# A change to a kernel

A Trainium2 kernel in raw Bass. Each change is traced through the code before it is run; then its result is given, and at the end why.

## The inputs

From the reference program:

~~~python
kernel_name = 'mk_xattn_ffn_d1_seqx_r8_7d802f'
~~~

The reference program's inputs, by name, type and shape:

~~~text
x: float32 [8, 56, 128]
ctx_768: float32 [8, 1500, 96]
L0_xattn_Wq: float32 [128, 512]
L0_xattn_Wk: float32 [96, 512]
L0_xattn_Wv: float32 [96, 512]
L0_xattn_Wout: float32 [512, 128]
L0_xattn_bout: float32 [128]
L0_ffn_clip_x: float32 [1]
L0_ffn_clip_down: float32 [1]
L0_ffn_w_gate: float32 [352, 128]
L0_ffn_w_up: float32 [352, 128]
L0_ffn_w_down: float32 [128, 352]
~~~

## The kernel

This version passes the check below. Parts that the changes do not touch are left out, as marked.

~~~python
import concourse.bass as bass
from concourse import mybir
from contextlib import ExitStack
F32 = mybir.dt.float32
F32R = mybir.dt.float32r
BF16 = mybir.dt.bfloat16
I8 = mybir.dt.int8
ACT = mybir.ActivationFunctionType
ALU = mybir.AluOpType
AX = mybir.AxisListType
B, S, D = 8, 56, 128
M, C = 1500, 96
H, DH = 8, 64
F = 352
KT = 125
T = M // KT
HQ = H * S
G = 4
GQ = HQ // G
MC = 500
NM = M // MC
CHUNKS = G * NM
PAIRS = B // 2
TOK = 2 * S
ALLTOK = B * S
LAG = 3
LO_POOL = tuple(range(0, T, 2))
LO_DVE = tuple(range(1, T, 2))
HALF_T = T // 2
THIRD_T = T // 3
FIRST_CHUNK_PLAN = (0, 0, 1, 0, 1, 2, 2, 2, 2, 2)
FULL_HEADS = 2
LOOP_QUERIES = ((4, 5), (6,), (7,))
HP = H // 2
RING = 4
SCALE = DH ** -0.5
EPS = 1e-5
QMAX = 127.0
CTX_ROWS = (slice(0, 112), slice(112, KT))
PACKED = [(g, j) for g in range(2) for j in range(3)]
HALVES = [slice(0, ALLTOK // 2), slice(ALLTOK // 2, ALLTOK)]
FT = [(0, 128), (128, 128), (256, 96)]
def chunks_at(b, t):
    if t >= T - 2:
        return [(b + 2, t - (T - 2))] if b + 2 < B else []
    if b + 1 >= B:
        return []
    if b == 0:
        return [(1, c) for c in range(sum(FIRST_CHUNK_PLAN[:t]), sum(FIRST_CHUNK_PLAN[:t + 1]))]
    if b == B - 2:
        return [(b + 1, c) for c in ((2, 3) if t == 0 else (t + 3,) if t + 3 < CHUNKS else ())]
    return [(b + 1, t + 2)]
def lo_before(n, tiles):
    return len(tiles) * (n // T) + sum(t < n % T for t in tiles)
def program(nc, x_d, ctxT_d, ctx_d, wqkT_d, wvT_d, wout_d, misc_d, wg_d, wu_d, wd_d, out_d):
    stack = ExitStack()
    with stack:
        def sb(name, shape, dt=F32):
            return stack.enter_context(nc.sbuf_tensor(name, shape, dt))
        def ps(name, cols=512, dt=F32):
            return stack.enter_context(nc.psum_tensor(name, [128, cols], dt))
        def sem(name):
            return stack.enter_context(nc.semaphore(name))
        ident = sb("ident", [128, 128])
        ident16 = sb("ident16", [128, 128], BF16)
        wqkT = sb("wqkT", [2 * DH, HP, D + C])
# ... lines 67 to 86 left out
        stats2, mv2 = sb("stats2", [TOK, 6]), sb("mv2", [TOK, 2])
        veps2, rstd2, nt2 = sb("veps2", [TOK, 1]), sb("rstd2", [TOK, 1]), sb("nt2", [TOK, 1])
        late_stats, late_mv = sb("late_stats", [TOK, 6]), sb("late_mv", [TOK, 2])
        shift2 = sb("shift2", [TOK, 1])
        late_veps, late_rstd, late_nt = sb("late_veps", [TOK, 1]), sb("late_rstd", [TOK, 1]), sb("late_nt", [TOK, 1])
        late_x, late_max = sb("late_x", [TOK, D]), sb("late_max", [TOK, 1])
        q_hi = sb("q_hi", [C + 1, B, HQ], F32R)
# ... lines 94 to 102 left out
        e_full = sb("e_full", [KT, RING, HQ])
# ... lines 104 to 130 left out
        hs = sb("hs", [128, 3])
        h8 = sb("h8", [128, 3, ALLTOK], I8)
        hq = sb("hq", [128, 3, ALLTOK], BF16)
        x1T, y = sb("x1T", [D, ALLTOK]), sb("y", [D, ALLTOK])
        warm = sb("warm", [1, 2])
        filler = sb("filler", [128, 1], BF16)
        q_full = [buf[0:C, j, TOK:ALLTOK] for buf in (silu, hh) for j in range(3)]
        p_sw = ps("p_sw", 2 * 512)
        p_m = ps("p_m", NM * 512)
        p_n = ps("p_n", NM * 512)
        p_s = [p_sw[:, 512 * i:512 * i + 512] for i in range(2)]
        p_mb = [p_m[:, 512 * i:512 * i + 512] for i in range(NM)]
        p_nb = [p_n[:, 512 * i:512 * i + 512] for i in range(NM)]
        p_o, p_x = p_nb[0:2], p_nb[2]
        q_banks = [p_s[1], p_s[0], p_mb[0], p_mb[1], p_o[1], p_mb[2], p_mb[1], p_o[1]]
        qk_banks = [p_s, p_nb[0:2], p_s, p_s]
        first_q = [bank[0:C, 2 * TOK * k:2 * TOK * (k + 1)] for bank in (p_x, p_s[1]) for k in range(2)]
        g0_banks = [p_x, p_o[1]]
        g_banks = [None, p_x, p_s[1]]
        u0_banks = [p_mb[0], p_s[0]]
        u2_banks = [p_mb[2], p_o[0]]
        u_banks = p_mb
        xh_banks = [p_o[0], p_s[1]]
        y_banks = [p_o[0], p_o[1]]
        names = """
            x0_loaded x_loaded vo_loaded misc_loaded ffn_loaded filler_made warm_made ident_made consts_made ones_made minus_made minus_copied
            ln_step ln0_step pow_made xn_made xn3_made xnT_made xnT_copied wqk_made wqk_copied wvo_made wvo_copied clip_exp clip_step
            first_q_made first_q_hi_made first_q_full_made ctxT0_hi_made ctxT0_rest_made ctxT1_hi_made first_ctxT_lo_made first_ctx_hi_made
            first_q_lo_made first_max_made xn0_made shift_made xb_made q_made q_hi_made q_full_made q_lo_made last_q_lo_made row_made ctxT_hi_made ctxT_lo_made ctx_hi_made ctx_lo_made
            max_scored chunk_max_made max_made scored exp_made lo_made lo_dve_made pv_done norm_step attn_made last_attn_made
            projected x1_made x1_kept ln2_step veps2_made pow2_made x_centred xh_made inverted inv_second inv_third late_x_made last_centred shift2_made late_projected late_kept late_step late_veps_made late_pow late_xh_made
            w_step w_quantised sig_spread wT_made wT_copied
            xhT_made x1T_made x1T_copied xmax3_step xmax_step xmax_spread xscale_made x8_made x_quantised
            gate_made up_made up2_made silu_made h_made last_h_made h_step hmax_ready hmax_spread hs_made
            h8_made h1_quantised h_quantised y_made y_step out_stored""".split()
        sems = {n: sem(n) for n in names}
        s = type("Sems", (), sems)
        qk_loaded = [sem(f"qk_loaded{k}") for k in range(3)]
# ... lines 169 to 173 left out
        block = stack.enter_context(nc.Block())
        def pair0(tile, heads):
            return tile[0:C, 0:2, heads.start * S:heads.stop * S].rearrange("p b (h i) -> p h b i", i=S)
        def by_batch(bank):
            return bank.rearrange("p (h b i) -> p h b i", b=2, i=S)
        def key_piece(k):
            return slice(k * MC, (k + 1) * MC)
        def wait_ctxT_hi(eng, b, k):
            if b == 0 and k == 0:
                eng.wait_ge(s.ctxT0_hi_made, 1)
            elif b == 0:
                eng.wait_ge(s.ctxT0_rest_made, k)
            elif b == 1:
                eng.wait_ge(s.ctxT1_hi_made, k + 1)
            else:
                eng.wait_ge(s.ctxT_hi_made, NM * (b - 2) + k + 1)
        def wait_ctxT_lo(eng, b):
            if b == 0:
                eng.wait_ge(s.first_ctxT_lo_made, NM)
            else:
                eng.wait_ge(s.ctxT_lo_made, NM * b)
        def wait_ctxT_in(eng, b):
            if b % 2:
                eng.wait_ge(ctxT_loaded[1], 16 * (b // 2 + 1))
            else:
                eng.wait_ge(ctxT_loaded[0], 16 * (b // 2))
        @block.sync
        def _(sp):
            def load_ctxT(b):
                sp.dma_start(ctxT_in[b % 2][:, :], ctxT_d[b, :, :]).then_inc(ctxT_loaded[b % 2], 16)
            def load_ctx(b):
                for rows in CTX_ROWS:
                    sp.dma_start(ctx_in[b % 2][rows, :, :].rearrange("k t c -> k (t c)"), ctx_d[b, rows, :])\
                        .then_inc(ctx_loaded[b % 2], 16)
            def move_max(b, g):
                sp.wait_ge(s.max_made, G * (b - 1) + g + 1)
                sp.dma_start(q_hi[C:C + 1, b, g * GQ:(g + 1) * GQ].bitcast(F32),
                             maxima[b % 2][:, g:g + 1]).then_inc(max_moved[b % 2], 16)
            sp.dma_start(x_in[:, 0, :], x_d[:, 0, :]).then_inc(s.x0_loaded, 16)
            for j in range(2):
                sp.dma_start(wqkT[:, j, :], wqkT_d[:, j, :]).then_inc(qk_loaded[j], 16)
            for k in range(NM):
                sp.dma_start(ctxT_in[0][:, key_piece(k)], ctxT_d[0, :, key_piece(k)]).then_inc(first_ctxT_loaded[k], 16)
            sp.dma_start(wqkT[:, 2:HP, :], wqkT_d[:, 2:HP, :]).then_inc(qk_loaded[2], 16)
            sp.wait_ge(first_ctxT_loaded[1], 16)
            load_ctxT(1)
            load_ctx(0)
            sp.wait_ge(s.minus_made, 1)
            for p in range(1, 3):
                sp.dma_start(ctxT_hi[p][C:C + 1, :].bitcast(F32), ctxT_hi[0][C:C + 1, :].bitcast(F32)).then_inc(s.minus_copied, 16)
            for g in range(G - 2):
                sp.wait_ge(s.first_max_made, g + 1)
                sp.dma_start(q_hi[C:C + 1, 0, g * GQ:(g + 1) * GQ].bitcast(F32), maxima[0][:, g:g + 1])\
                    .then_inc(max_moved[0], 16)
            wait_ctxT_lo(sp, 0)
            load_ctx(1)
            load_ctxT(2)
            sp.dma_start(wvT[:, :, :], wvT_d).then_inc(s.vo_loaded, 16)
            sp.dma_start(wout[:, :, :], wout_d).then_inc(s.vo_loaded, 16)
            sp.dma_start(misc[:, :], misc_d).then_inc(s.misc_loaded, 16)
            sp.dma_start(wg[:, 0:2, :], wg_d[0:256, :].rearrange("(t p) h -> p t h", p=128)).then_inc(s.ffn_loaded, 16)
            sp.dma_start(wg[0:96, 2, :], wg_d[256:F, :]).then_inc(s.ffn_loaded, 16)
            sp.dma_start(wu[:, 0:2, :], wu_d[0:256, :].rearrange("(t p) h -> p t h", p=128)).then_inc(s.ffn_loaded, 16)
            sp.dma_start(wu[0:96, 2, :], wu_d[256:F, :]).then_inc(s.ffn_loaded, 16)
            sp.dma_start(wd[:, :], wd_d).then_inc(s.ffn_loaded, 16)
            for b in range(B - 1):
                for g in range(G):
                    move_max(b + 1, g)
                if b + 2 < B:
                    sp.wait_ge(s.ctx_lo_made, 3 * (b + 1))
                    load_ctx(b + 2)
                if b + 3 < B:
                    wait_ctxT_lo(sp, b + 1)
                    load_ctxT(b + 3)
            sp.wait_ge(s.y_step, 2)
            sp.dma_start(out_d[:, HALVES[0]], y[:, HALVES[0]]).then_inc(s.out_stored, 16)
            sp.wait_ge(s.out_stored, 32)
        @block.gpsimd
        def _(pool):
# ... lines 253 to 270 left out
            pool.wait_ge(s.pow_made, 2)
            three = slice(1, PAIRS)
            pool.tensor_tensor(nt[:, three], rstd[:, three], rstd[:, three], ALU.mult).then_inc(s.pow_made, 1)
            pool.wait_ge(s.pow_made, 3)
            pool.tensor_tensor(nt[:, three], nt[:, three], veps[:, three], ALU.mult).then_inc(s.pow_made, 1)
            pool.wait_ge(s.pow_made, 4)
            pool.tensor_scalar(nt[:, three], nt[:, three], 3.0, None, ALU.subtract).then_inc(s.pow_made, 1)
            pool.wait_ge(s.pow_made, 5)
            pool.tensor_tensor(rstd[:, three], nt[:, three], rstd[:, three], ALU.mult).then_inc(s.pow_made, 1)
            pool.wait_ge(s.pow_made, 6)
            pool.tensor_tensor(nt[:, three], minus_mean[:, three], rstd[:, three], ALU.mult).then_inc(s.shift_made, 1)
            pool.wait_ge(s.shift_made, 1)
            pool.tensor_scalar(xn[:, 3, :], x_in[:, 3, :], mv[:, 3, 0:1], rstd[:, 3:4], ALU.subtract, ALU.mult).then_inc(s.xn3_made, 1)
            pool.wait_ge(s.ctxT0_hi_made, 1)
            pool.wait_ge(s.ctxT0_rest_made, 2)
            for k in range(NM):
                pool.tensor_tensor(ctxT_lo[0][:, key_piece(k)], ctxT_in[0][:, key_piece(k)], ctxT_hi[0][0:C, key_piece(k)],
                                   ALU.subtract).then_inc(s.first_ctxT_lo_made, 1)
            pool.wait_ge(s.first_q_full_made, 3)
            def split_first_q_lo(b):
                pool.tensor_tensor(q_lo[:, b, :], e_full[0:C, b, :], q_hi[0:C, b, :], ALU.subtract)\
                    .then_inc(s.first_q_lo_made, 1)
                pool.wait_ge(s.first_q_lo_made, b + 1)
            split_first_q_lo(0)
            pool.wait_ge(ctx_loaded[0], 32)
            pool.tensor_copy(ctx_hi[0][:, :, 0:C], ctx_in[0][:, :, :]).then_inc(s.first_ctx_hi_made, 1)
            pool.wait_ge(s.first_ctx_hi_made, 1)
            def split_q_lo(h):
                pool.wait_ge(s.q_full_made, h + 1)
                pool.tensor_tensor(q_lo[:, 2:B, h * S:(h + 1) * S],
                                   q_full[h].rearrange("p (b i) -> p b i", i=S),
                                   q_hi[0:C, 2:B, h * S:(h + 1) * S], ALU.subtract).then_inc(s.q_lo_made, 1)
                pool.wait_ge(s.q_lo_made, h + 1)
            def split_ctxT_lo(b, k):
                wait_ctxT_hi(pool, b, k)
                if k == 0 and b >= 2:
                    pool.wait_ge(s.scored, T * (b - 1))
                pool.tensor_tensor(ctxT_lo[b % 2][:, key_piece(k)], ctxT_in[b % 2][:, key_piece(k)],
                                   ctxT_hi[b % 3][0:C, key_piece(k)], ALU.subtract).then_inc(s.ctxT_lo_made, 1)
                pool.wait_ge(s.ctxT_lo_made, NM * (b - 1) + k + 1)
            def split_ctx_lo(b, k):
                if b:
                    pool.wait_ge(s.ctx_hi_made, 2 * (b - 1) + (1 if k == 0 else 2))
                if k == 0 and b >= 2:
                    pool.wait_ge(s.pv_done, T * (b - 1))
                tiles = slice(k * THIRD_T, (k + 1) * THIRD_T)
                pool.tensor_tensor(ctx_lo[b % 2][:, tiles, :], ctx_in[b % 2][:, tiles, :], ctx_hi[b % 2][:, tiles, 0:C],
                                   ALU.subtract).then_inc(s.ctx_lo_made, 1)
                pool.wait_ge(s.ctx_lo_made, 3 * b + k + 1)
# ... lines 320 to 375 left out
            pool.tensor_scalar(late_nt[:, :], late_rstd[:, :], late_rstd[:, :], late_veps[:, :], ALU.mult, ALU.mult)\
                .then_inc(s.late_pow, 1)
            pool.wait_ge(s.veps2_made, PAIRS - 1)
            pool.tensor_tensor(rstd2[:, :], veps2[:, :], minus_half[:, 0:1], ALU.pow).then_inc(s.pow2_made, 1)
            pool.wait_ge(s.silu_made, 3)
            pool.wait_ge(s.up2_made, 1)
            pool.tensor_tensor(hh[0:96, 2, HALVES[1]], silu[0:96, 2, HALVES[1]], up2[:, HALVES[1]], ALU.mult)\
                .then_inc(s.last_h_made, 1)
        @block.scalar
        def _(act):
            act.wait_ge(s.warm_made, 1)
            act.activation(warm[:, :], warm[:, :], ACT.Exp)
            act.dma_start(x_in[:, 1:PAIRS, :], x_d[:, 1:PAIRS, :]).then_inc(s.x_loaded, 16)
            def copy_wqk(j, banks):
                act.wait_ge(s.wqk_made, j + 1)
                act.activation(wqk[:, :, j, :], banks[:, 0:1024].rearrange("d (k c) -> d k c", k=2)[:, :, 0:C], ACT.Copy)\
                    .then_inc(s.wqk_copied, 1)
            def split_first_q(g):
                act.wait_ge(s.first_q_made, g + 1)
                heads = slice(2 * g, 2 * g + 2)
                act.activation(pair0(q_hi, heads), by_batch(first_q[g]), ACT.Copy).then_inc(s.first_q_hi_made, 1)
                act.activation(pair0(e_full, heads), by_batch(first_q[g]), ACT.Copy).then_inc(s.first_q_full_made, 1)
            copy_wqk(0, p_sw)
            act.wait_ge(s.xnT_made, 1)
            act.activation(xnT[:, 0:TOK], p_mb[2][:, 0:TOK], ACT.Copy, scale=-0.5).then_inc(s.xnT_copied, 1)
            split_first_q(0)
            copy_wqk(1, p_n)
            def normalised(p):
                act.activation(xn[:, p, :], x_in[:, p, :], ACT.Identity, bias=nt[:, p:p + 1], scale=rstd[:, p:p + 1])\
                    .then_inc(s.xn_made, 1)
            split_first_q(1)
            act.wait_ge(s.wqk_made, 3)
            act.activation(wqk[:, :, 2:HP, :].rearrange("d k j c -> d k (j c)"),
                           p_sw[:, 0:1024].rearrange("d (k c) -> d k c", k=2)[:, :, 0:2 * C], ACT.Copy).then_inc(s.wqk_copied, 1)
            act.wait_ge(s.shift_made, 1)
            normalised(1)
            normalised(2)
            act.wait_ge(s.first_q_made, G)
            for g in range(2, G):
                act.activation(pair0(q_hi, slice(2 * g, 2 * g + 2)), by_batch(first_q[g]), ACT.Copy).then_inc(s.first_q_hi_made, 1)
            act.wait_ge(s.xnT_made, 2)
            act.activation(xnT[:, TOK:ALLTOK], p_s[0][:, 0:ALLTOK - TOK], ACT.Copy, scale=-0.5).then_inc(s.xnT_copied, 1)
            act.activation(pair0(e_full, slice(4, H)), by_batch(p_s[1][0:C, 0:HQ]), ACT.Copy).then_inc(s.first_q_full_made, 1)
            def row_copy():
                act.wait_ge(s.row_made, 1)
                act.activation(q_hi[C:C + 1, 0, 2 * GQ:HQ], p_mb[2][C:C + 1, 2 * GQ:HQ], ACT.Copy).then_inc(max_moved[0], 32)
            def split_q(h):
                q_psum = q_banks[h][0:C, TOK:ALLTOK]
                act.wait_ge(s.q_made, h + 1)
                act.activation(q_hi[0:C, 2:B, h * S:(h + 1) * S], q_psum.rearrange("p (b i) -> p b i", i=S), ACT.Copy)\
                    .then_inc(s.q_hi_made, 1)
                if h < FULL_HEADS:
                    act.activation(q_full[h], q_psum, ACT.Copy).then_inc(s.q_full_made, 1)
            def ctxT1_hi(k):
                if k == 0:
                    wait_ctxT_in(act, 1)
                act.activation(ctxT_hi[1][0:C, key_piece(k)], ctxT_in[1][:, key_piece(k)], ACT.Copy)\
                    .then_inc(s.ctxT1_hi_made, 1)
            ctxT1_hi(0)
# ... lines 435 to 439 left out
            def split_ctxT_hi(b, k):
                if k == 0:
                    wait_ctxT_in(act, b)
                    if b >= 3:
                        act.wait_ge(s.scored, T * (b - 2))
                act.activation(ctxT_hi[b % 3][0:C, key_piece(k)], ctxT_in[b % 2][:, key_piece(k)], ACT.Copy)\
                    .then_inc(s.ctxT_hi_made, 1)
            def split_ctx_hi(b, k):
                if k == 0:
                    act.wait_ge(ctx_loaded[b % 2], 32 * (b // 2 + 1))
                    if b >= 2:
                        act.wait_ge(s.pv_done, T * (b - 1))
                tiles = slice(k * HALF_T, (k + 1) * HALF_T)
                act.activation(ctx_hi[b % 2][:, tiles, 0:C], ctx_in[b % 2][:, tiles, :], ACT.Copy)\
                    .then_inc(s.ctx_hi_made, 1)
            for n in range(T * B):
# ... lines 456 to 460 left out
                if b == 2 and t in (1, 2, 5):
                    j = t // 2
                    act.activation(wvo[C:128, :, j, :], wvo[32 * j:32 * j + 32, :, 3, :], ACT.Copy).then_inc(s.wvo_copied, 1)
                if b == 1 and t == 2:
                    act.wait_ge(s.misc_loaded, 16)
# ... lines 466 to 474 left out
                else:
                    if b == 1 and t == 11:
                        act.wait_ge(s.wvo_made, 1)
                        for par, bank in enumerate((p_o[0], p_x)):
                            act.activation(wvo[0:C, :, par::2, :], bank[0:C, 0:HP * D].rearrange("p (g j c) -> p g j c", g=2, c=D),
                                           ACT.Copy).then_inc(s.wvo_copied, 1)
                    if n == LO_DVE[0]:
                        act.wait_ge(s.first_max_made, G)
# ... lines 483 to 499 left out
            for k in range(2):
                blocks = slice(k * (HQ // 64), (k + 1) * (HQ // 64))
                act.wait_ge(s.inverted, k + 1)
                act.activation(inv_t[32:64, blocks], inv_t[0:32, blocks], ACT.Copy).then_inc(s.inv_second, 1)
            act.wait_ge(s.late_projected, 1)
            act.activation(x1[:, PAIRS - 2, :], p_o[0][0:TOK, 0:D], ACT.Copy).then_inc(s.late_kept, 1)
            act.activation(warm[:, :], sig127[0:1, :], ACT.Silu)
            act.wait_ge(s.shift2_made, 1)
            act.activation(x1_now[:, :], p_x[0:TOK, 0:D], ACT.Identity, bias=shift2[:, :], scale=0.5)\
                .then_inc(s.last_centred, 1)
            for k, dst in enumerate((wgT[:, :], wuT[:, :], wdT[:, :, :])):
                src = p_mb[k].bitcast(BF16)
                if k == 2:
                    act.wait_ge(s.late_x_made, 1)
                    act.wait_ge(s.late_pow, 3)
                    act.activation(xh[:, PAIRS - 2, :], late_x[:, :], ACT.Copy, scale=late_rstd[:, :]).then_inc(s.late_xh_made, 1)
                act.wait_ge(s.wT_made, k + 1)
                if k < 2:
                    act.activation(dst, src[:, 0:F], ACT.Copy).then_inc(s.wT_copied, 1)
                else:
                    act.activation(dst[:, 0:2, :], src[:, 0:2 * D].rearrange("p (f n) -> p f n", n=D), ACT.Copy)
                    act.activation(dst[0:96, 2, :], src[0:96, 2 * D:3 * D], ACT.Copy).then_inc(s.wT_copied, 1)
            act.wait_ge(s.x1T_made, 1)
            act.activation(x1T[:, :], p_s[0][:, 0:ALLTOK], ACT.Copy).then_inc(s.x1T_copied, 1)
            act.wait_ge(s.xmax_step, 5)
            others = HALVES[1]
            act.activation(x8[:, others], xh_banks[1][:, others], ACT.Copy, scale=xs[:, 2:3]).then_inc(s.x8_made, 1)
            act.wait_ge(s.xscale_made, 1)
            for k, cols in enumerate(HALVES):
# ... lines 529 to 540 left out
            act.wait_ge(s.hs_made, 1)
            act.activation(h8[:, 1, :], hh[:, 1, 0:ALLTOK], ACT.Copy, scale=hs[:, 2:3]).then_inc(s.h8_made, 1)
            act.wait_ge(s.h8_made, 1)
            for cols in HALVES:
                act.activation(hq[:, 1, cols], h8[:, 1, cols], ACT.Copy).then_inc(s.h1_quantised, 1)
            act.wait_ge(s.y_step, 3)
            act.dma_start(out_d[:, HALVES[1]], y[:, HALVES[1]]).then_inc(s.out_stored, 16)
        @block.vector
        def _(dve):
# ... lines 550 to 557 left out
            dve.wait_ge(s.ln0_step, 2)
            dve.tensor_scalar(veps[:, 0:1], mv[:, 0, 1:2], EPS, None, ALU.add).then_inc(s.ln0_step, 1)
            dve.wait_ge(s.x_loaded, 16)
            for p in range(1, PAIRS):
# ... lines 562 to 578 left out
            dve.tensor_scalar(minus_mean[:, 1:PAIRS], mv[:, 1:PAIRS, 0], -1.0, None, ALU.mult)
            dve.tensor_scalar(veps[:, 1:PAIRS], mv[:, 1:PAIRS, 1], EPS, None, ALU.add).then_inc(s.ln_step, 1)
            dve.wait_ge(first_ctxT_loaded[0], 16)
            dve.tensor_copy(ctxT_hi[0][0:C, key_piece(0)], ctxT_in[0][:, key_piece(0)]).then_inc(s.ctxT0_hi_made, 1)
# ... lines 583 to 585 left out
            def first_max(g):
                dve.wait_ge(s.max_scored, NM * (g + 1))
                banks = (p_m, p_n)[g % 2][0:GQ, :].rearrange("p (k c) -> p k c", k=NM)
                dve.reduce_max(maxima[0][:, g:g + 1], banks[:, :, 0:MC], AX.XY).then_inc(s.first_max_made, 1)
            def split_q_lo(h):
                dve.wait_ge(s.q_hi_made, h + 1)
                heads_q = slice(h * S, (h + 1) * S)
                dve.tensor_tensor(q_lo[:, 2:B, heads_q],
                                  q_banks[h][0:C, TOK:ALLTOK].rearrange("p (b i) -> p b i", i=S),
                                  q_hi[0:C, 2:B, heads_q], ALU.subtract).then_inc(s.last_q_lo_made, 1)
            def chunk(b, c):
                dve.wait_ge(s.max_scored, CHUNKS * b + c + 1)
                dve.reduce_max(chunk_max[:, c // NM, c % NM:c % NM + 1], p_mb[c % NM][0:GQ, 0:MC], AX.X)\
                    .then_inc(s.chunk_max_made, 1)
            def group(b, g):
                dve.wait_ge(s.chunk_max_made, CHUNKS * (b - 1) + NM * g + NM)
                dve.reduce_max(maxima[b % 2][:, g:g + 1], chunk_max[:, g, :], AX.X).then_inc(s.max_made, 1)
            for g in range(G):
                first_max(g)
            def e_lo_from_psum(n):
                k = n % RING
                dve.wait_ge(s.exp_made, 2 * n + 2)
                dve.tensor_tensor(e_lo[:, k, :], p_x[0:KT, 0:HQ], e_hi[:, k, :], ALU.subtract).then_inc(s.lo_dve_made, 1)
            def normalise(b, par, step):
                done = 5 * b
                if step == 0:
                    dve.wait_ge(s.pv_done, T * b + T)
                    dve.transpose(den_t[:, :], p_o[par][C:128, 0:HQ]).then_inc(s.norm_step, 1)
                elif step == 1:
                    dve.wait_ge(s.norm_step, done + 1)
# ... lines 616 to 641 left out
                def columns(k, cols, blocks, heads):
                    dve.transpose(den_t[:, cols], p_o[1][C:128, cols]).then_inc(step[k], 1)
                def invert(k, cols, blocks, heads):
                    dve.wait_ge(step[k], 1)
                    dve.reciprocal(inv_t[0:32, blocks], den_t[:, cols].rearrange("p (k j) -> p k j", j=32)[:, :, 0])\
                        .then_inc(s.inverted, 1)
                def rows(k, cols, blocks, heads):
                    dve.wait_ge(s.inverted, k + 1)
                    dve.wait_ge(s.inv_second, k + 1)
                    dve.wait_ge(s.inv_third, k + 1)
                    dve.transpose(inv[:, cols], inv_t[:, blocks].unsqueeze(2).to_broadcast([C, n_blocks, 32]))\
                        .then_inc(step[k], 1)
                def scale(first, n_heads):
                    cols = slice(first * S, (first + n_heads) * S)
                    dve.tensor_tensor(attn[0:C, first // 4, first % 4:first % 4 + n_heads, 1, :],
                                      p_o[1][0:C, cols].rearrange("p (h i) -> p h i", i=S),
                                      inv[:, cols].rearrange("p (h i) -> p h i", i=S), ALU.mult)\
                        .then_inc(s.last_attn_made, 1)
# ... lines 660 to 672 left out
            def residual(p, step):
# ... lines 674 to 683 left out
                elif step == 2:
                    dve.wait_ge(s.ln2_step, 2 * p + 1)
                    dve.tensor_scalar(x1[:, p, :], x1_now[:, :], 1.0, None, ALU.mult).then_inc(s.x1_kept, 1)
                    dve.bn_aggr(mv2[:, :], stats2[:, :]).then_inc(s.ln2_step, 1)
                else:
                    dve.wait_ge(s.ln2_step, 2 * p + 2)
                    dve.tensor_scalar(veps2[:, :], mv2[:, 1:2], EPS, None, ALU.add).then_inc(s.veps2_made, 1)
            def layernorm2(p):
                dve.tensor_scalar(x1_now[:, :], x1_now[:, :], mv2[:, 0:1], None, ALU.subtract)\
                    .then_inc(s.x_centred, 1)
                dve.wait_ge(s.pow2_made, 4 * p + 4)
                dve.wait_ge(s.x_centred, p + 1)
                dve.tensor_scalar(xh[:, p, :], x1_now[:, :], rstd2[:, :], -0.5, ALU.mult, ALU.mult).then_inc(s.xh_made, 1)
# ... lines 697 to 699 left out
            def quantise_weights(step):
                if step == 0:
                    dve.wait_ge(s.ffn_loaded, 80)
                    for k, w in ((0, wg), (3, wu)):
                        dve.reduce_max(wmax[:, k:k + 2], w[:, 0:2, :], AX.X, apply_absolute_value=True)
                        dve.reduce_max(wmax[0:96, k + 2:k + 3], w[0:96, 2, :], AX.X, apply_absolute_value=True)
                    dve.reduce_max(wmax[:, 6:7], wd[:, :], AX.X, apply_absolute_value=True).then_inc(s.w_step, 1)
                elif step == 1:
                    dve.wait_ge(s.w_step, 2)
                    dve.tensor_scalar(wscale[:, :], wmax[:, :], 1.0 / QMAX, None, ALU.mult).then_inc(s.w_step, 1)
                    dve.wait_ge(s.w_step, 3)
                    dve.reciprocal(winv[:, :], wscale[:, :]).then_inc(s.w_step, 1)
                elif step < 4:
                    dve.wait_ge(s.w_step, 4)
                    for w, q, r, cols in (jobs[0:3], jobs[3:])[step - 2]:
                        dve.tensor_scalar(w8[0:w.shape[0], cols], w, r, None, ALU.mult).then_inc(s.w_step, 1)
                else:
                    for n in (range(4), range(4, 7))[step - 4]:
# ... lines 718 to 720 left out
            for b in range(B):
# ... lines 722 to 724 left out
                for t in range(T):
# ... lines 726 to 755 left out
                    if b == B - 1 and t == 6:
                        dve.reduce_max(xmax[:, 0:2], xh[:, 0:2, :], AX.X, apply_absolute_value=True).then_inc(s.xmax3_step, 1)
                    if b == B - 1 and t == 8:
                        dve.wait_ge(s.xmax3_step, 1)
                        dve.reduce_max(xmax[:, 3:4], xmax[:, 0:2], AX.X).then_inc(s.xmax3_step, 1)
                    if b == B - 1 and t == 9:
                        dve.wait_ge(s.xmax3_step, 2)
                        dve.tensor_scalar(xmax[:, 2:3], xmax[:, 3:4], -1.0, None, ALU.mult).then_inc(s.xmax_step, 1)
            e_lo_from_psum(T * B - 1)
            normalise_last()
            late = PAIRS - 2
            dve.wait_ge(s.late_kept, 1)
            dve.bn_stats(late_stats[:, :], x1[:, late, :]).then_inc(s.late_step, 1)
            dve.wait_ge(s.late_step, 1)
            dve.bn_aggr(late_mv[:, :], late_stats[:, :]).then_inc(s.late_step, 1)
            dve.wait_ge(s.late_step, 2)
            dve.tensor_scalar(late_veps[:, :], late_mv[:, 1:2], EPS, None, ALU.add).then_inc(s.late_veps_made, 1)
            dve.tensor_scalar(late_x[:, :], x1[:, late, :], late_mv[:, 0:1], -0.5, ALU.subtract, ALU.mult)\
                .then_inc(s.late_x_made, 1)
            dve.wait_ge(s.projected, PAIRS - 1)
            dve.bn_stats(stats2[:, :], p_x[0:TOK, 0:D]).then_inc(s.ln2_step, 1)
            dve.wait_ge(s.ln2_step, 2 * PAIRS - 3)
            dve.bn_aggr(mv2[:, :], stats2[:, :]).then_inc(s.ln2_step, 1)
            dve.wait_ge(s.ln2_step, 2 * PAIRS - 2)
            dve.tensor_scalar(veps2[:, :], mv2[:, 1:2], EPS, None, ALU.add).then_inc(s.veps2_made, 1)
            dve.tensor_scalar(shift2[:, :], mv2[:, 0:1], -0.5, None, ALU.mult).then_inc(s.shift2_made, 1)
            dve.wait_ge(s.late_x_made, 1)
            dve.reduce_max(late_max[:, :], late_x[:, :], AX.X, apply_absolute_value=True).then_inc(s.late_step, 1)
            dve.wait_ge(s.late_pow, 2)
            dve.scalar_tensor_tensor(late_rstd[:, :], late_nt[:, :], 3.0, late_rstd[:, :], ALU.subtract, ALU.mult)\
                .then_inc(s.late_pow, 1)
            dve.wait_ge(s.last_centred, 1)
            dve.reduce_max(xmax1[:, :], x1_now[:, :], AX.X, apply_absolute_value=True).then_inc(s.xmax_step, 1)
            dve.wait_ge(s.xmax_step, 1)
            dve.wait_ge(s.late_pow, 3)
            dve.wait_ge(s.late_step, 3)
            dve.scalar_tensor_tensor(xmax[:, 2:3], late_max[:, :], late_rstd[:, :], xmax[:, 2:3], ALU.mult, ALU.min)\
                .then_inc(s.late_step, 1)
            dve.wait_ge(s.pow2_made, 4 * (PAIRS - 2) + 1)
            newton_one(dve, rstd2[:, :], nt2[:, :], veps2[:, :], s.ln2_step, 2 * (PAIRS - 1))
            dve.wait_ge(s.xmax_step, 2)
            dve.wait_ge(s.late_step, 4)
            dve.scalar_tensor_tensor(xmax[:, 3:4], xmax1[:, :], rstd2[:, :], xmax[:, 2:3], ALU.mult, ALU.min)\
                .then_inc(s.xmax_step, 1)
            dve.tensor_scalar(xh[:, PAIRS - 1, :], x1_now[:, :], rstd2[:, :], -1.0, ALU.mult, ALU.mult)\
                .then_inc(s.xh_made, 1)
            dve.tensor_copy(x1[:, PAIRS - 1, :], p_x[0:TOK, 0:D]).then_inc(s.x1_kept, 1)
            dve.wait_ge(s.xmax_spread, 1)
            dve.reduce_max(xs[:, 1:2], p_mb[0][:, 0:TOK], AX.X).then_inc(s.xmax_step, 1)
            dve.wait_ge(s.xmax_step, 4)
            dve.reciprocal(xs[:, 2:3], xs[:, 1:2]).then_inc(s.xmax_step, 1)
            own, others = HALVES
            dve.wait_ge(s.xmax_step, 5)
            dve.wait_ge(s.xhT_made, 1)
            dve.tensor_scalar(x8[:, own], xh_banks[0][:, own], xs[:, 2:3], None, ALU.mult).then_inc(s.xmax_step, 1)
            dve.wait_ge(s.xmax_step, 6)
            dve.tensor_copy(xq[:, own], x8[:, own]).then_inc(s.x_quantised, 1)
            dve.tensor_scalar(xscale[:, :], wscale[:, 0:6], xs[:, 1:2], None, ALU.mult).then_inc(s.xscale_made, 1)
            dve.wait_ge(s.x8_made, 1)
            dve.tensor_copy(xq[:, others], x8[:, others]).then_inc(s.x_quantised, 1)
            def multiply(f, bank, cols, n_silu, n_up):
                fn = FT[f][1]
                dve.wait_ge(s.up_made, n_up)
                dve.wait_ge(s.silu_made, n_silu)
                dve.scalar_tensor_tensor(hh[0:fn, f, cols], bank[0:fn, cols], xscale[0:fn, 3 + f:4 + f],
                                         silu[0:fn, f, cols], ALU.mult, ALU.mult).then_inc(s.h_made, 1)
            for k, cols in enumerate(HALVES):
                multiply(0, u0_banks[k], cols, k + 1, k + 1)
            multiply(2, u2_banks[0], own, 3, 3)
            dve.wait_ge(s.h_made, 2)
            dve.reduce_max(h_flat[:, 3 * ALLTOK:3 * ALLTOK + 1], hh[:, 0, :], AX.X, apply_absolute_value=True).then_inc(s.h_step, 1)
            multiply(1, u_banks[1], slice(0, ALLTOK), 4, 4)
            dve.wait_ge(s.h_made, 4)
            dve.wait_ge(s.last_h_made, 1)
            dve.wait_ge(s.h_step, 1)
            dve.reduce_max(hmax1[:, :], h_flat[:, ALLTOK:3 * ALLTOK + 1], AX.X, apply_absolute_value=True)\
                .then_inc(s.hmax_ready, 1)
            dve.wait_ge(s.hmax_spread, 1)
            dve.reduce_max(hs[:, 1:2], p_o[0][:, 0:128], AX.X).then_inc(s.h_step, 1)
            dve.wait_ge(s.h_step, 2)
            dve.reciprocal(hs[:, 2:3], hs[:, 1:2]).then_inc(s.hs_made, 1)
            dve.wait_ge(s.hs_made, 1)
            for f in (0, 2):
                fn = FT[f][1]
                dve.tensor_scalar(h8[0:fn, f, :], hh[0:fn, f, 0:ALLTOK], hs[0:fn, 2:3], None, ALU.mult).then_inc(s.h_step, 1)
            dve.wait_ge(s.h_step, 3)
            dve.tensor_copy(hq[:, 0, :], h8[:, 0, :]).then_inc(s.h_quantised, 1)
            dve.wait_ge(s.h_step, 4)
            for cols in HALVES:
                dve.tensor_copy(hq[0:96, 2, cols], h8[0:96, 2, cols]).then_inc(s.h_quantised, 1)
            dve.tensor_tensor(hs[:, 0:1], hs[:, 1:2], wscale[:, 6:7], ALU.mult).then_inc(s.y_step, 1)
            dve.wait_ge(s.y_step, 1)
            for k, cols in enumerate(HALVES):
                dve.wait_ge(s.y_made, k + 1)
                dve.scalar_tensor_tensor(y[:, cols], y_banks[k][:, 0:ALLTOK // 2], hs[:, 0:1], x1T[:, cols],
                                         ALU.mult, ALU.add).then_inc(s.y_step, 1)
        @block.tensor
        def _(pe):
            def busy(n, bank, cols=512):
                for _ in range(n):
                    pe.matmul(bank[:, 0:cols], filler[:, :].to_broadcast([128, 128]),
                              filler[:, :].to_broadcast([128, cols]), start=True, stop=True)
            pe.wait_ge(s.filler_made, 1)
            busy(7, p_x)
            def weights_qk(j):
                if j < HP - 1:
                    pe.wait_ge(qk_loaded[j], 16)
                if j == 2:
                    pe.wait_ge(s.wqk_copied, 1)
                at = C if j == HP - 1 else 0
                for k in range(2):
                    rows = slice(k * DH, (k + 1) * DH)
                    last = pe.matmul(qk_banks[j][k][:, at:at + C], wqkT[rows, j, 0:D], wqkT[rows, j, D:D + C], start=True, stop=True)
                return last
# ... lines 870 to 874 left out
            busy(5, p_x, 128)
            def first_max_chunks(g):
                pe.wait_ge(s.first_q_hi_made, g + 1)
                if g >= 2:
                    pe.wait_ge(s.first_max_made, g - 1)
                for k in range(NM):
                    if g == 1 and k == 2:
                        pe.wait_ge(s.first_q_full_made, 2)
                    if g == 0:
                        wait_ctxT_hi(pe, 0, k)
                    pe.matmul((p_mb, p_nb)[g % 2][k][0:GQ, 0:MC], q_hi[0:C, 0, g * GQ:(g + 1) * GQ],
                              ctxT_hi[0][0:C, key_piece(k)], start=True, stop=True).then_inc(s.max_scored, 1)
# ... lines 887 to 912 left out
            def scores_hi(n):
                b, t = divmod(n, T)
                if t == 0:
                    pe.wait_ge(max_moved[b % 2], 16 * G * (b // 2 + 1))
                pe.matmul(p_s[n % 2][0:KT, 0:HQ], ctxT_hi[b % 3][:, t * KT:(t + 1) * KT], q_hi[:, b, :], start=False, stop=True)\
                    .then_inc(s.scored, 1)
# ... lines 919 to 943 left out
            def project(p):
                pe.wait_ge(s.attn_made, 2 * p + 2)
                if p == 0:
                    pe.wait_ge(s.wvo_copied, 5)
                for n, (g, j) in enumerate(PACKED):
                    last = pe.matmul(p_o[1][0:TOK, 0:D], attn[:, g, j, :, :].rearrange("c b i -> c (b i)"), wvo[:, g, j, :],
                                     start=(n == 0), stop=(n == 5))
                last.then_inc(s.projected, 1)
            def project_late(p):
                pe.wait_ge(s.attn_made, B - 1)
                pe.matmul(p_o[0][0:TOK, 0:D], ident[0:TOK, 0:TOK], xb[:, p, :], start=True, stop=False)
                for n, (g, j) in enumerate(PACKED):
                    last = pe.matmul(p_o[0][0:TOK, 0:D], attn_late[:, g, j, :, :].rearrange("c b i -> c (b i)"),
                                     wvo[:, g, j, :], start=False, stop=(n == 5))
                last.then_inc(s.late_projected, 1)
            def project_last(p):
                pe.wait_ge(s.lo_dve_made, len(LO_DVE) * B)
                pe.wait_ge(s.x1_made, PAIRS - 2)
                pe.matmul(p_x[0:TOK, 0:D], ident[0:TOK, 0:TOK], xb[:, p, :], start=True, stop=False)
                for h in range(H):
                    pe.wait_ge(s.last_attn_made, 1 + h // 2)
                    last = pe.matmul(p_x[0:TOK, 0:D], attn[0:C, h // 4, h % 4, :, :].rearrange("c b i -> c (b i)"),
                                     wvo[0:C, h // 4, h % 4, :], start=False, stop=(h == H - 1))
                last.then_inc(s.projected, 1)
            def weights_vo():
                pe.wait_ge(s.vo_loaded, 32)
                pe.wait_ge(s.attn_made, 1)
                pe.wait_ge(s.lo_dve_made, lo_before(T + 11, LO_DVE))
                for j in range(HP):
                    for k, bank in enumerate((p_o[0], p_x)):
                        rows = slice(k * DH, (k + 1) * DH)
                        last = pe.matmul(bank[0:C, j * D:(j + 1) * D], wvT[rows, j, :], wout[rows, j, :],
                                         start=True, stop=True)
                last.then_inc(s.wvo_made, 1)
            def transpose_weights(k):
                o = p_mb[k].bitcast(BF16)
                for f, (f0, fn) in enumerate(FT):
                    if k < 2:
                        last = pe.transpose(o[:, f0:f0 + fn], (wg_q, wu_q)[k][0:fn, f, :], ident16[0:fn, 0:fn])
                    else:
                        last = pe.transpose(o[0:fn, f * D:(f + 1) * D], wd_q[:, f0:f0 + fn], ident16[:, :])
                last.then_inc(s.wT_made, 1)
            def query(h):
                if h == 0:
                    pe.wait_ge(s.first_q_full_made, 3)
                elif h == 1:
                    pe.wait_ge(s.xnT_copied, 2)
                elif h < 4:
                    pe.wait_ge(s.first_max_made, G - 1)
                elif h == 4:
                    pe.wait_ge(s.first_max_made, G)
                elif h >= 6:
                    pe.wait_ge(s.last_q_lo_made, h - 4)
                pe.matmul(q_banks[h][0:C, TOK:ALLTOK], wqk[:, h % 2, h // 2, :], xnT[:, TOK:ALLTOK], start=True, stop=True)\
                    .then_inc(s.q_made, 1)
            def row(g):
                return pe.matmul(p_mb[2][C:C + 1, g * GQ:(g + 1) * GQ], maxima[0][:, g:g + 1], ident[0:GQ, 0:GQ],
                                 start=True, stop=True)
            def first_queries(g):
                for k in range(2):
                    last = pe.matmul(first_q[g][:, k * TOK:(k + 1) * TOK], wqk[:, k, g, :], xnT[:, 0:TOK], start=True, stop=True)
                last.then_inc(s.first_q_made, 1)
            pe.wait_ge(s.wqk_copied, 1)
            pe.wait_ge(s.xnT_copied, 1)
            first_queries(0)
            weights_qk(1).then_inc(s.wqk_made, 1)
            busy(2, p_s[0], 128)
            first_max_chunks(0)
            pe.wait_ge(s.wqk_copied, 2)
            pe.wait_ge(s.first_q_full_made, 1)
            first_queries(1)
            weights_qk(2)
            weights_qk(3).then_inc(s.wqk_made, 1)
            first_max_chunks(1)
            pe.wait_ge(s.wqk_copied, 3)
            first_queries(2)
            first_queries(3)
            pe.wait_ge(s.xn_made, 2)
            pe.wait_ge(s.xn3_made, 1)
            for p in range(1, PAIRS):
                last = pe.transpose(p_s[0][:, (p - 1) * TOK:p * TOK], xn[:, p, :], ident[0:TOK, 0:TOK])
            last.then_inc(s.xnT_made, 1)
            first_max_chunks(2)
            first_max_chunks(3)
            pe.wait_ge(s.xnT_copied, 2)
            query(0)
            query(1)
            query(2)
            pe.wait_ge(s.first_max_made, G - 1)
            row(2)
            pe.wait_ge(s.first_max_made, G)
            row(3).then_inc(s.row_made, 1)
            query(3)
            pe.wait_ge(s.ones_made, 2)
            pe.wait_ge(s.minus_made, 1)
# ... lines 1039 to 1092 left out
            def gate(f):
                f0, fn = FT[f]
                pe.matmul(g_banks[f][0:fn, 0:ALLTOK], wgT[:, f0:f0 + fn], xq[:, :], start=True, stop=True)\
                    .then_inc(s.gate_made, 1)
# ... lines 1097 to 1102 left out
            for k in (1, 0):
                last = pe.matmul(u2_banks[k][0:96, HALVES[k]], wuT[:, 256:F], xq[:, HALVES[k]], start=True, stop=True)
            last.then_inc(s.up_made, 1)
            pe.wait_ge(s.silu_made, 1)
            gate(1)
            pe.matmul(u_banks[1][:, 0:ALLTOK], wuT[:, 128:256], xq[:, :], start=True, stop=True).then_inc(s.up_made, 1)
            pe.wait_ge(s.silu_made, 2)
            busy(11, p_o[1])
            pe.wait_ge(s.hmax_ready, 1)
            pe.matmul(p_o[0][:, 0:128], hmax1[:, 0:1].to_broadcast([128, 128]), ident_sig[1][:, :],
                      start=True, stop=True).then_inc(s.hmax_spread, 1)
            busy(7, p_o[1])
            pe.wait_ge(s.h_quantised, 1)
            for k, cols in enumerate(HALVES):
                pe.matmul(y_banks[k][:, 0:ALLTOK // 2], wdT[:, 0, :], hq[:, 0, cols], start=True, stop=False)
            for k, cols in enumerate(HALVES):
                pe.wait_ge(s.h1_quantised, k + 1)
                pe.matmul(y_banks[k][:, 0:ALLTOK // 2], wdT[:, 1, :], hq[:, 1, cols], start=False, stop=False)
                pe.wait_ge(s.h_quantised, k + 2)
                pe.matmul(y_banks[k][:, 0:ALLTOK // 2], wdT[0:96, 2, :], hq[0:96, 2, cols], start=False, stop=True)\
                    .then_inc(s.y_made, 1)
def newton_one(dve, r, t, v, step, n):
    dve.scalar_tensor_tensor(t, r, r, v, ALU.mult, ALU.mult).then_inc(step, 1)
    dve.wait_ge(step, n + 1)
    dve.scalar_tensor_tensor(r, t, 3.0, r, ALU.subtract, ALU.mult).then_inc(step, 1)
    dve.wait_ge(step, n + 2)
def kernel(x, ctx_768, L0_xattn_Wq, L0_xattn_Wk, L0_xattn_Wv, L0_xattn_Wout, L0_xattn_bout,
           L0_ffn_clip_x, L0_ffn_clip_down, L0_ffn_w_gate, L0_ffn_w_up, L0_ffn_w_down):
    import numpy as np
    from concourse import bacc
    from concourse.bass_utils import run_bass_kernel_spmd
# ... lines 1134 to 1151 left out
    args = [nc.dram_tensor(k, v.shape, mybir.dt.from_np(v.dtype), kind="ExternalInput").ap() for k, v in arrays.items()]
    out = nc.dram_tensor("out_d", (D, ALLTOK), F32, kind="ExternalOutput").ap()
# ... lines 1154 to 1158 left out
~~~

## The check

Each version is built for the chip and then run in the instruction-level simulator with its race detector on. The run must end, and the outputs must be finite and agree with the reference within bounds. A version can fail by a data race, a semaphore race, a deadlock, NaN or inf, wrong values, a read of memory that it has not written, or a refusal by the build. The simulator fills memory that was never written with NaN and refuses most reads of bytes that still belong to an earlier tile. The race detector takes semaphore waits and drains, with what follows from them, as order. Queue order serves between TensorE's matmuls and transposes, except in the row-tile case below; on another engine it does not order a compute instruction's write after an earlier compute instruction's read, whatever the distance. It also counts as data races, when nothing orders them, two engines on one PSUM bank and 32-partition quadrant, reads included; two matmuls from different row tiles of one tiling mode into one bank and quadrant; and two Pool instructions in which different Q7 cores both read or both write the same 16 partitions, the cores being counted from each operand's start partition. A wait on an engine's compute instruction covers its earlier compute instructions. Most reads of SBUF or PSUM bytes last written under another tensor's name are refused, padding included.

## Change 1, to the kernel above

~~~diff
--- before.py
+++ after.py
@@ -210,8 +210,7 @@
                 sp.dma_start(q_hi[C:C + 1, b, g * GQ:(g + 1) * GQ].bitcast(F32),
                              maxima[b % 2][:, g:g + 1]).then_inc(max_moved[b % 2], 16)
             sp.dma_start(x_in[:, 0, :], x_d[:, 0, :]).then_inc(s.x0_loaded, 16)
-            for j in range(2):
-                sp.dma_start(wqkT[:, j, :], wqkT_d[:, j, :]).then_inc(qk_loaded[j], 16)
+            sp.dma_start(wqkT[:, 0, :], wqkT_d[:, 0, :]).then_inc(qk_loaded[0], 16)
             for k in range(NM):
                 sp.dma_start(ctxT_in[0][:, key_piece(k)], ctxT_d[0, :, key_piece(k)]).then_inc(first_ctxT_loaded[k], 16)
             sp.dma_start(wqkT[:, 2:HP, :], wqkT_d[:, 2:HP, :]).then_inc(qk_loaded[2], 16)
@@ -385,6 +384,7 @@
         def _(act):
             act.wait_ge(s.warm_made, 1)
             act.activation(warm[:, :], warm[:, :], ACT.Exp)
+            act.dma_start(wqkT[:, 1, :], wqkT_d[:, 1, :]).then_inc(qk_loaded[1], 16)
             act.dma_start(x_in[:, 1:PAIRS, :], x_d[:, 1:PAIRS, :]).then_inc(s.x_loaded, 16)
             def copy_wqk(j, banks):
                 act.wait_ge(s.wqk_made, j + 1)
@@ -408,10 +408,9 @@
             act.activation(wqk[:, :, 2:HP, :].rearrange("d k j c -> d k (j c)"),
                            p_sw[:, 0:1024].rearrange("d (k c) -> d k c", k=2)[:, :, 0:2 * C], ACT.Copy).then_inc(s.wqk_copied, 1)
             act.wait_ge(s.shift_made, 1)
-            normalised(1)
-            normalised(2)
-            act.wait_ge(s.first_q_made, G)
             for g in range(2, G):
+                normalised(g - 1)
+                act.wait_ge(s.first_q_made, g + 1)
                 act.activation(pair0(q_hi, slice(2 * g, 2 * g + 2)), by_batch(first_q[g]), ACT.Copy).then_inc(s.first_q_hi_made, 1)
             act.wait_ge(s.xnT_made, 2)
             act.activation(xnT[:, TOK:ALLTOK], p_s[0][:, 0:ALLTOK - TOK], ACT.Copy, scale=-0.5).then_inc(s.xnT_copied, 1)
@@ -772,15 +771,15 @@
             dve.tensor_scalar(late_veps[:, :], late_mv[:, 1:2], EPS, None, ALU.add).then_inc(s.late_veps_made, 1)
             dve.tensor_scalar(late_x[:, :], x1[:, late, :], late_mv[:, 0:1], -0.5, ALU.subtract, ALU.mult)\
                 .then_inc(s.late_x_made, 1)
+            dve.wait_ge(s.late_x_made, 1)
+            dve.reduce_max(late_max[:, :], late_x[:, :], AX.X, apply_absolute_value=True).then_inc(s.late_step, 1)
             dve.wait_ge(s.projected, PAIRS - 1)
             dve.bn_stats(stats2[:, :], p_x[0:TOK, 0:D]).then_inc(s.ln2_step, 1)
             dve.wait_ge(s.ln2_step, 2 * PAIRS - 3)
             dve.bn_aggr(mv2[:, :], stats2[:, :]).then_inc(s.ln2_step, 1)
             dve.wait_ge(s.ln2_step, 2 * PAIRS - 2)
+            dve.tensor_scalar(shift2[:, :], mv2[:, 0:1], -0.5, None, ALU.mult).then_inc(s.shift2_made, 1)
             dve.tensor_scalar(veps2[:, :], mv2[:, 1:2], EPS, None, ALU.add).then_inc(s.veps2_made, 1)
-            dve.tensor_scalar(shift2[:, :], mv2[:, 0:1], -0.5, None, ALU.mult).then_inc(s.shift2_made, 1)
-            dve.wait_ge(s.late_x_made, 1)
-            dve.reduce_max(late_max[:, :], late_x[:, :], AX.X, apply_absolute_value=True).then_inc(s.late_step, 1)
             dve.wait_ge(s.late_pow, 2)
             dve.scalar_tensor_tensor(late_rstd[:, :], late_nt[:, :], 3.0, late_rstd[:, :], ALU.subtract, ALU.mult)\
                 .then_inc(s.late_pow, 1)
@@ -838,11 +837,11 @@
             for f in (0, 2):
                 fn = FT[f][1]
                 dve.tensor_scalar(h8[0:fn, f, :], hh[0:fn, f, 0:ALLTOK], hs[0:fn, 2:3], None, ALU.mult).then_inc(s.h_step, 1)
-            dve.wait_ge(s.h_step, 3)
-            dve.tensor_copy(hq[:, 0, :], h8[:, 0, :]).then_inc(s.h_quantised, 1)
             dve.wait_ge(s.h_step, 4)
             for cols in HALVES:
-                dve.tensor_copy(hq[0:96, 2, cols], h8[0:96, 2, cols]).then_inc(s.h_quantised, 1)
+                for f in (0, 2):
+                    fn = FT[f][1]
+                    dve.tensor_copy(hq[0:fn, f, cols], h8[0:fn, f, cols]).then_inc(s.h_quantised, 1)
             dve.tensor_tensor(hs[:, 0:1], hs[:, 1:2], wscale[:, 6:7], ALU.mult).then_inc(s.y_step, 1)
             dve.wait_ge(s.y_step, 1)
             for k, cols in enumerate(HALVES):
@@ -1018,12 +1017,12 @@
             pe.wait_ge(s.wqk_copied, 3)
             first_queries(2)
             first_queries(3)
+            first_max_chunks(2)
             pe.wait_ge(s.xn_made, 2)
             pe.wait_ge(s.xn3_made, 1)
             for p in range(1, PAIRS):
                 last = pe.transpose(p_s[0][:, (p - 1) * TOK:p * TOK], xn[:, p, :], ident[0:TOK, 0:TOK])
             last.then_inc(s.xnT_made, 1)
-            first_max_chunks(2)
             first_max_chunks(3)
             pe.wait_ge(s.xnT_copied, 2)
             query(0)
@@ -1112,13 +1111,12 @@
             pe.matmul(p_o[0][:, 0:128], hmax1[:, 0:1].to_broadcast([128, 128]), ident_sig[1][:, :],
                       start=True, stop=True).then_inc(s.hmax_spread, 1)
             busy(7, p_o[1])
-            pe.wait_ge(s.h_quantised, 1)
             for k, cols in enumerate(HALVES):
+                pe.wait_ge(s.h_quantised, 2 * k + 1)
                 pe.matmul(y_banks[k][:, 0:ALLTOK // 2], wdT[:, 0, :], hq[:, 0, cols], start=True, stop=False)
-            for k, cols in enumerate(HALVES):
                 pe.wait_ge(s.h1_quantised, k + 1)
                 pe.matmul(y_banks[k][:, 0:ALLTOK // 2], wdT[:, 1, :], hq[:, 1, cols], start=False, stop=False)
-                pe.wait_ge(s.h_quantised, k + 2)
+                pe.wait_ge(s.h_quantised, 2 * k + 2)
                 pe.matmul(y_banks[k][:, 0:ALLTOK // 2], wdT[0:96, 2, :], hq[0:96, 2, cols], start=False, stop=True)\
                     .then_inc(s.y_made, 1)
 def newton_one(dve, r, t, v, step, n):
~~~

### Trace

1. The hunks, in the diff's order.
 - SP: the load of `wqkT[:, 1, :]` leaves the queue; `qk_loaded[0]` stays.
 - ACT: the same load is issued after the warm-up `Exp`, ahead of the `x_in` load, with +16 on `qk_loaded[1]`.
 - ACT: `normalised(1)`, `normalised(2)`, one wait for `first_q_made` 4 and two copies become a loop: `normalised(g - 1)`, a wait for `g + 1`, a copy of `first_q[g]`, for g = 2, 3. It touches `xn`, `q_hi`, and PSUM bank `p_s[1]`.
 - DVE: the `late_max` reduction moves before the wait on `projected`; `shift2` moves ahead of `veps2`. Semaphores `late_step`, `shift2_made`, `veps2_made`.
 - DVE: the `hq` copies for f = 0 are split by half and interleaved with f = 2; `h_quantised` goes from 3 increments to 4.
 - PE: `first_max_chunks(2)` moves before the wait on `xn_made` and the transposes into `p_s[0]`.
 - PE: the final matmuls run half by half, with waits for `h_quantised` of 2k+1 and 2k+2.

2. The moved load. Does `qk_loaded[1]` still reach 16 exactly once? SP now issues j = 0 and the 2:HP slice; ACT issues j = 1. `weights_qk(1)` does `pe.wait_ge(qk_loaded[j], 16)`, and only the ACT transfer increments that semaphore. The three destination slices are disjoint. ACT may issue DMAs, as the `x_in` load already does. The ACT wait before it is `warm_made` 1, which does not depend on `wqkT`. Closed.

3. The ACT loop, first trip, g = 2. ACT has passed `act.wait_ge(s.shift_made, 1)`, runs `normalised(1)` (xn_made 1), waits for `first_q_made` 3 and then reads `by_batch(first_q[2])` into `q_hi` heads 4 and 5. Second trip, g = 3: `normalised(2)` (xn_made 2), wait for 4, read `first_q[3]`. The totals of `xn_made` and `first_q_hi_made` are as before, 2 and 4. The question is what else touches the bank when the count is only 3.

4. The bank. `first_q = [bank[0:C, 2 * TOK * k:2 * TOK * (k + 1)] for bank in (p_x, s[1]...)]` is, in the code's names, over `(p_x, p_s[1])` with k in 0, 1. TOK is 112, so `first_q[0]` and `first_q[1]` are columns 0:224 and 224:448 of `p_x`, and `first_q[2]` and `first_q[3]` are columns 0:224 and 224:448 of `p_s[1]`. Both of the latter lie on partitions 0 to 95, so in quadrants 0, 1 and 2 of one bank.

5. The writers of that bank. PE runs `pe.wait_ge(s.wqk_copied, 3)`, `first_queries(2)`, `first_queries(3)`, with no wait between the two calls. `first_queries(g)` is two matmuls into `first_q[g]`; the second increments `first_q_made`. So the count is 3 when the second matmul of g = 2 ends, and the two matmuls of g = 3 into columns 224:448 of `p_s[1]` may follow at once. ACT's wait for 3 is met at that moment.

6. Does anything order ACT's read of `first_q[2]` with those two matmuls? One direction would need PE to wait for `first_q_hi_made` 3 before `first_queries(3)`; that wait is in `first_max_chunks(2)`, which comes after. The other direction would need ACT to wait for 4; the wait is now `g + 1` = 3. `normalised(1)` in front of the read gives no semaphore order: it may end before or after the matmuls. The `shift_made` wait is on Pool's work, and the printed lines show no link from it to `first_queries(3)`. The Trainium skill's PSUM page says that two engines on one bank and 32-partition quadrant collide even at disjoint columns. The check counts the pair as a data race whatever the columns. The removed line `act.wait_ge(s.first_q_made, G)` was what ordered the pair.

7. Contrast with g = 0 and 1, to check that the reading is right. `split_first_q(0)` also waits for `g + 1`, but PE has `pe.wait_ge(s.first_q_full_made, 1)` before `first_queries(1)`, so ACT has left `p_x` before PE writes it again. No such line stands between `first_queries(2)` and `first_queries(3)`. The suspicion is followed through to a failure.

8. Cycles around the moved `first_max_chunks(2)`. It waits for `first_q_hi_made` 3 and `first_max_made` 1. ACT reaches the third increment after `normalised(1)` and `first_q_made` 3, which PE has already produced. DVE's `first_max(0)` needs `max_scored` 3, already issued. Then PE waits for `xn_made` 2, which follows ACT's g = 2 copy. No cycle shows in the printed lines. The chunk writes `p_mb`, which DVE's `first_max(0)` has released; the transposes write `p_s[0]`, another bank than ACT's `p_s[1]`.

9. The late statistics. `late_step` still goes 1 (bn_stats), 2 (bn_aggr), 3 (reduce_max), and the wait for 3 before `xmax[:, 2:3]` still means `late_max`. The reduction waits for `late_x_made` 1 itself. `shift2` comes after the wait for `ln2_step` 6, so `mv2` is written and `bn_stats` has left `p_x` when ACT's read starts. `veps2` reads `mv2` too, and `veps2_made` keeps its count. DVE's next read of `p_x` is behind `last_centred`. Closed.

10. The `hq` order. `h_step` stands at 2 after `hs[:, 1:2]`; the two `h8` instructions bring 3 and 4, and the wait for 4 covers both. The copies give `h_quantised`: 1 = half 0 of f 0, 2 = half 0 of f 2, 3 = half 1 of f 0, 4 = half 1 of f 2. PE at k = 0 waits for 1, then `h1_quantised` 1, then 2; at k = 1 for 3, 2, 4. Each matches the half and f it reads. `fn` is 128 and 96, so the partitions are as before.

11. The final banks. Half 0 accumulates in `p_o[0]` and half 1 in `p_o[1]`, each opened by its own `start=True`. DVE may read `p_o[0]` after `y_made` 1 while PE writes `p_o[1]`; the banks differ. DVE's earlier read of `p_o[0]` for `hs` is covered by the wait for `h_quantised` 1. Closed.

12. Weighing. One fault is found: ACT's copy of `first_q[2]` and PE's matmuls of `first_queries(3)` touch bank `p_s[1]`, quadrants 0 to 2, without order on any schedule. It leads to no deadlock, the counts all hold, and the values in columns 0:224 are not rewritten, so a data race on a PSUM bank is the first failure to be expected. Lines left out around the ACT and PE code could not add a wait between two adjacent printed calls. The forecast is a data race.

Verdict before the run: it fails with a data race (chance of passing: 3 in 100).

### Result

The version failed with a data race.

~~~text
PsumBankConflict: PSUM bank conflict (core 0): Activation READ(p_sw) and the earlier PE WRITE(p_sw) both use PSUM bank 1, partitions 0-31, and nothing orders them: the earlier instruction is PE instruction #40 and engine Activation is only synchronized with PE instructions through #38.
Prior Instruction I-1834 :  PE Matmult out=[dt.float32@p_sw_set+848:[[1024, 96], [1, 112]]] in=[dt.float32@xnT_set:[[448, 128], [1, 112]], dt.float32@wqk_set+672:[[768, 128], [1, 96]]] start_tensor_calc=True stop_tensor_calc=True tile_size=(128, 128) tile_position=(0, 0)  update:S[first_q_made]++1
Current Instruction I-569 : ACT Activation wait:S[first_q_made]>=3 out=[dt.float32r@q_hi_set+224:[[3584, 96], [56, 2], [448, 2], [1, 56]]] in=[dt.float32@p_sw_set+512:[[1024, 96], [1, 224]], 0, 1, 0] func=ActivationFunctionType.Copy  update:S[first_q_hi_made]++1
~~~

## Trying a fix

Step 6 found this race: I-569 waits for `first_q_made` 3, PE instruction #38, and reads `p_sw` columns 512 to 735; I-1834, instruction #40, is the second matmul of `first_queries(3)`, at 848. ACT must wait for `G`; PE then needs no new wait.

~~~diff
--- before.py
+++ after.py
@@ -411,5 +411,5 @@
             for g in range(2, G):
                 normalised(g - 1)
-                act.wait_ge(s.first_q_made, g + 1)
+                act.wait_ge(s.first_q_made, G)
                 act.activation(pair0(q_hi, slice(2 * g, 2 * g + 2)), by_batch(first_q[g]), ACT.Copy).then_inc(s.first_q_hi_made, 1)
             act.wait_ge(s.xnT_made, 2)
~~~

The count 4 comes from the last matmul into `p_s[1]`, so both copies follow every write there. PE reaches it without needing either copy, so no cycle arises, and `normalised(1)` still runs before the wait. The moved chunks, the late statistics and the `hq` counts hold in the printed lines; a left-out reader of `late_step` or `veps2` is the remaining risk, and a small one. Chance of passing: 92 in 100.

The patched version passed the check.

The pass confirms that ACT's wait for `G` orders the pair; it tests none of the other hunks alone, and the patched version was not run on a chip. The patch cures the fault but gives up the g = 2 copy's earlier start. The forecast's "the last matmul into `p_s[1]`" and "every write there" are false: `query(0)` writes `p_s[1]` later, behind `first_q_full_made` 3. Untested: with ACT's wait left at `g + 1`, putting `first_max_chunks(2)` before `first_queries(3)` would also order the pair.

## Why change 1 failed

The rule is that two engines must not use one PSUM bank and 32-partition quadrant with nothing to order them, even at disjoint columns; it stands in the check and on the Trainium skill's PSUM page. Before the change, `act.wait_ge(s.first_q_made, G)` stood in front of both copies and kept those copies off the bank until PE's two calls had ended.

A chip is exposed too: the PSUM page reports an error and mostly wrong reads when such accesses overlap.

The trace in hindsight. The forecast before the first run was right. Steps 5 and 6 decided it. Step 4 misquotes the list, printing "s[1]..." where the code has `(p_x, p_s[1])`, and gives the right reading in the same sentence. Step 8's absence of a cycle is not shown by the failing run, which stopped at the conflict; the patched version keeps the moved `first_max_chunks(2)` and runs to the end. Steps 2, 9, 10 and 11 are likewise supported by that pass, since the patch alters none of those lines.

To carry over. When a consumer's semaphore wait is lowered so that it starts after an earlier producer, list which PSUM banks and quadrants the instructions it no longer waits for touch, and check that something else orders them; disjoint columns of one bank and quadrant do not separate two engines.
